# A change to a kernel

A Trainium2 kernel in raw Bass. Each change is traced through the code before it is run; then its result is given, and at the end why.

## The kernel

This version passes the check below.

~~~python
from contextlib import ExitStack
import concourse.bass as bass
from concourse import mybir
F32 = mybir.dt.float32
BF16 = mybir.dt.bfloat16
I32 = mybir.dt.int32
ALU = mybir.AluOpType
ACT = mybir.ActivationFunctionType
P = 128
QUAD = 4
ROWS = P // QUAD
PARTS = 3
def interaction_tower(nc, x_T, ids, ids_looked, looked, gathered, w_pairs, w_dense, b1, w2, b2, w3, out):
    D, B = x_T.shape
    _, TILES, NGATH = ids.shape
    NLOOK = len(looked)
    F = NLOOK + NGATH
    H1, H2 = w2.shape[1] * P, w2.shape[2]
    KT = w_pairs.shape[1]
    M1, M2 = H1 // P, H2 // P
    LAST = TILES - 1
    GROUPS = [g for k in range(KT) if (g := [f for f in range(QUAD * k + 1, min(QUAD * k + QUAD, F) + 1) if f > NLOOK])]
    NG = len(GROUPS)
    QS = P // QUAD
    UNITS = 2
    QU = QS // UNITS
    GBANKS = 3
    NMAX = 2 * P
    EARLY_KT = KT - 2
    EARLY = QUAD * EARLY_KT
    LATE = F - EARLY
    CH = looked[0].shape[0] // 125
    LP = looked[0].shape[0] // CH
    MLP = {1: (0, 2 * P), 2: (2 * P, P), 3: (3 * P, P)}
    mlp_nr = {t: n for n, t in enumerate(sorted(MLP))}
    LOOK_AFTER = {1: 0, 2: 1, 4: 2, 5: 3}
    passes = []
    for t in range(TILES):
        for k in range(NG):
            passes.append(("turn", t, k))
            if t == 0 and k in LOOK_AFTER:
                passes.append(("look", 0, LOOK_AFTER[k]))
    pass_nr = {what: n for n, what in enumerate(passes)}
    assert sum(w == "look" for w, _, _ in passes) == NLOOK
    with ExitStack() as ctx:
        def sb(name, shape, dt=F32):
            return ctx.enter_context(nc.sbuf_tensor(name, shape, dt))
        def psum(name, shape):
            return ctx.enter_context(nc.psum_tensor(name, shape, F32))
        def sem(name):
            return ctx.enter_context(nc.semaphore(name))
        ids_sb = sb("ids_sb", [P, TILES, NGATH], I32)
        rows = sb("rows", [P, TILES, NGATH, D])
        feat = sb("feat", [P, TILES, QS, QUAD, ROWS])
        prod = sb("prod", [P, KT, B])
        xT = sb("xT", [P, B])
        ident = sb("ident", [P, P])
        idl = sb("idl", [P, NLOOK, B], I32)
        rownr = sb("rownr", [P, CH], I32)
        onehot = sb("onehot", [P, 2, CH, B], BF16)
        tab = sb("tab", [P, 2, CH, D])
        rest1 = sb("rest1", [P, 2, CH, D])
        rest2 = sb("rest2", [P, 2, CH, D], BF16)
        wp = sb("wp", [P, KT, H1])
        wd2 = sb("wd2", [P, 2, H1])
        wd = wd2[:, 0, :]
        w2s = sb("w2s", [P, M1, H2])
        w3s = sb("w3s", [P, M2])
        b1s = sb("b1s", [P, M1])
        b2s = sb("b2s", [P, M2])
        h1 = sb("h1", [P, M1, NMAX])
        h2 = sb("h2", [P, M2, NMAX])
        y = sb("y", [1, B])
        turned = psum("turned", [P, 2, 512])
        gram = psum("gram", [P, GBANKS, 512])
        h1p = psum("h1p", [P, 2, 512])
        h2p = psum("h2p", [P, 512])
        ids_in = sem("ids_in")
        idl_in = sem("idl_in")
        tab_in = [sem(f"tab_in_{e}") for e in range(NLOOK)]
        x_in = sem("x_in")
        wd_in = sem("wd_in")
        wp_in = sem("wp_in")
        w2_in = sem("w2_in")
        small_in = sem("small_in")
        rows_in = [[sem(f"rows_in_{t}_{k}") for k in range(NG)] for t in range(TILES)]
        ident_zero = sem("ident_zero")
        ident_ready = sem("ident_ready")
        rownr_ready = sem("rownr_ready")
        pads_zero = sem("pads_zero")
        feat_pad = sem("feat_pad")
        wd_ready = sem("wd_ready")
        dense_feat = sem("dense_feat")
        onehot_ready = sem("onehot_ready")
        rest1_ready = sem("rest1_ready")
        rest2_ready = sem("rest2_ready")
        turn_done = sem("turn_done")
        feat_ready = sem("feat_ready")
        gram_done = sem("gram_done")
        prod_ready = sem("prod_ready")
        prod_ready_act = sem("prod_ready_act")
        h1_done = sem("h1_done")
        h1_ready = sem("h1_ready")
        h2_done = sem("h2_done")
        h2_ready = sem("h2_ready")
        y_done = sem("y_done")
        y_ready = sem("y_ready")
        y_out = sem("y_out")
        def upper(words):
            return words.bitcast(BF16).rearrange("p c (d h) -> p c d h", h=2)[:, :, :, 1]
        block = ctx.enter_context(nc.Block())
        @block.sync
        def _(sp):
            sp.dma_start(ids_sb[:], ids).then_inc(ids_in, 16)
            sp.dma_start(idl[:], ids_looked.rearrange("(o e) s -> o e s", o=1).to_broadcast([P, NLOOK, B])).then_inc(idl_in, 16)
            def load_table(e):
                sp.dma_start(tab[0:LP, e % 2], looked[e].rearrange("(p c) d -> p c d", c=CH)).then_inc(tab_in[e], 16)
            load_table(0)
            sp.dma_start(xT[:], x_T).then_inc(x_in, 16)
            load_table(1)
            sp.dma_start(wd2[:], w_dense).then_inc(wd_in, 16)
            sp.dma_start(wp[:], w_pairs).then_inc(wp_in, 16)
            sp.dma_start(w2s[:], w2).then_inc(w2_in, 16)
            sp.dma_start(b1s[:], b1).then_inc(small_in, 16)
            sp.dma_start(b2s[:], b2).then_inc(small_in, 16)
            sp.dma_start(w3s[:], w3).then_inc(small_in, 16)
            for e in range(2, NLOOK):
                sp.wait_ge(turn_done, pass_nr["look", 0, e - 2] + 1)
                load_table(e)
            sp.wait_ge(y_ready, len(MLP))
            sp.dma_start(out, y[:]).then_inc(y_out, 16)
            sp.wait_ge(y_out, 16)
        @block.gpsimd
        def _(pool):
            nc.gpsimd.memset(ident[:], 0.0).then_inc(ident_zero, 1)
            nc.gpsimd.iota(rownr[:], pattern=[[1, CH]], base=0, channel_multiplier=CH).then_inc(rownr_ready, 1)
            pool.wait_ge(ident_zero, 1)
            nc.gpsimd.affine_select(out=ident[:], in_=ident[:], compare_op=ALU.not_equal, fill=1.0, base=0,
                                    pattern=[[-1, P]], channel_multiplier=1).then_inc(ident_ready, 1)
            pool.wait_ge(ids_in, 16)
            for t in range(TILES):
                for k, group in enumerate(GROUPS):
                    for f in group:
                        g = f - NLOOK - 1
                        pool.indirect_dma_start(
                            out=rows[:, t, g, :], out_offset=None, in_=gathered[g],
                            in_offset=bass.IndirectOffsetOnAxis(ap=ids_sb[:, t, g:g + 1], axis=0),
                        ).then_inc(rows_in[t][k], 16)
        @block.tensor
        def _(pe):
            def bank_free(n):
                if n >= 2:
                    pe.wait_ge(feat_ready, n - 1)
            def turn(t, k):
                n = pass_nr["turn", t, k]
                pe.wait_ge(rows_in[t][k], 16 * len(GROUPS[k]))
                bank_free(n)
                for i, f in enumerate(GROUPS[k]):
                    last = nc.tensor.transpose(turned[:, n % 2, i * P:(i + 1) * P], rows[:, t, f - NLOOK - 1, :],
                                               ident[:])
                last.then_inc(turn_done, 1)
            def look(e):
                n = pass_nr["look", 0, e]
                bank_free(n)
                parts = [upper(tab[0:LP, e % 2]), upper(rest1[0:LP, e % 2]), rest2[0:LP, e % 2]]
                pe.wait_ge(tab_in[e], 16)
                pe.wait_ge(onehot_ready, e + 1)
                for i, part in enumerate(parts):
                    if i:
                        pe.wait_ge((rest1_ready, rest2_ready)[i - 1], e + 1)
                    for c in range(CH):
                        last = nc.tensor.matmul(turned[:, n % 2, :], part[:, c, :], onehot[0:LP, e % 2, c, :],
                                                start=(i == 0 and c == 0), stop=(i == PARTS - 1 and c == CH - 1))
                last.then_inc(turn_done, 1)
            def gram_bank(n):
                if n >= GBANKS:
                    pe.wait_ge(prod_ready, n - GBANKS + 1)
                return n % GBANKS
            def products(t, u, places):
                n = t * UNITS + u
                needed = [nr for (what, tt, k), nr in pass_nr.items()
                          if what == "look" or (tt == t and GROUPS[k][-1] <= places)]
                pe.wait_ge(feat_ready, max(needed) + 1)
                bank = gram_bank(n)
                for q in range(QU):
                    for j in range(QUAD):
                        sample = feat[:, t, u * QU + q, j, :]
                        last = nc.tensor.matmul(gram[j * ROWS:j * ROWS + places, bank, q * places:(q + 1) * places],
                                                sample[:, 0:places], sample[:, 1:places + 1],
                                                start=True, stop=True, tile_position=(0, j * ROWS))
                last.then_inc(gram_done, 1)
            def late_products(u):
                n = TILES * UNITS + u
                pe.wait_ge(feat_ready, len(passes))
                pe.wait_ge(feat_pad, 1)
                bank = gram_bank(n)
                for q in range(QU):
                    four = feat[:, LAST, u * QU + q, :, :]
                    last = nc.tensor.matmul(gram[:, bank, q * QUAD * LATE:(q + 1) * QUAD * LATE],
                                            four.rearrange("p j f -> p (j f)"), four[:, :, EARLY + 1:F + 1],
                                            start=True, stop=True)
                last.then_inc(gram_done, 1)
            def layer1(t, half, ktiles, dense, stop):
                n, (s0, N) = mlp_nr[t], MLP[t]
                if n and dense:
                    pe.wait_ge(h1_ready, M1 * (n - 1) + 2 * half + 2)
                for m in (2 * half, 2 * half + 1):
                    to = h1p[:, half, (m % 2) * NMAX:(m % 2) * NMAX + N]
                    cols = slice(m * P, (m + 1) * P)
                    if dense:
                        last = nc.tensor.matmul(to, wd[:, cols], xT[:, s0:s0 + N], start=(m % 2 == 0), stop=False,
                                                skip_group_check=True)
                    for k in ktiles:
                        K = ROWS * min(QUAD, F - QUAD * k)
                        last = nc.tensor.matmul(to, wp[0:K, k, cols], prod[0:K, k, s0:s0 + N], start=False,
                                                stop=(stop and k == ktiles[-1]), skip_group_check=True)
                if stop:
                    last.then_inc(h1_done, 1)
            def layer2(t):
                n, (s0, N) = mlp_nr[t], MLP[t]
                if n:
                    pe.wait_ge(y_ready, n)
                for m in range(M2):
                    for k in range(M1):
                        if m == 0:
                            pe.wait_ge(h1_ready, M1 * n + k + 1)
                        last = nc.tensor.matmul(h2p[:, m * NMAX:m * NMAX + N], w2s[:, k, m * P:(m + 1) * P],
                                                h1[:, k, 0:N], start=(k == 0), stop=(k == M1 - 1))
                last.then_inc(h2_done, 1)
            def layer3(t):
                n, (s0, N) = mlp_nr[t], MLP[t]
                pe.wait_ge(h2_ready, n + 1)
                for k in range(M2):
                    last = nc.tensor.matmul(h2p[0:1, 0:N], w3s[:, k:k + 1], h2[:, k, 0:N],
                                            start=(k == 0), stop=(k == M2 - 1))
                last.then_inc(y_done, 1)
            def behind(t, k):
                if k < UNITS:
                    products(t, k, F)
                elif t in MLP and k in (2, 3):
                    if mlp_nr[t] == 0 and k == 2:
                        pe.wait_ge(wd_ready, 1)
                        pe.wait_ge(wp_in, 16)
                    pe.wait_ge(prod_ready, (t + 1) * UNITS)
                    layer1(t, k - 2, range(KT), True, True)
                elif t in MLP and k == 4:
                    if mlp_nr[t] == 0:
                        pe.wait_ge(w2_in, 16)
                    layer2(t)
                elif t in MLP and k == 5:
                    layer3(t)
            pe.wait_ge(ident_ready, 1)
            for what, t, k in passes:
                if what == "look":
                    look(k)
                    continue
                turn(t, k)
                if t == 1 and k == 0:
                    pe.wait_ge(dense_feat, 1)
                if t == LAST and GROUPS[k][-1] > EARLY:
                    continue
                if t:
                    behind(t - 1, k)
                if t == LAST and GROUPS[k][-1] == EARLY:
                    for later in range(k + 1, NG):
                        behind(t - 1, later)
                    for u in range(UNITS):
                        products(LAST, u, EARLY)
                    pe.wait_ge(prod_ready, TILES * UNITS)
                    for half in range(2):
                        layer1(LAST, half, range(EARLY_KT), True, False)
            for u in range(UNITS):
                late_products(u)
            pe.wait_ge(prod_ready, (TILES + 1) * UNITS)
            pe.wait_ge(prod_ready_act, UNITS)
            for half in range(2):
                layer1(LAST, half, range(EARLY_KT, KT), False, True)
            layer2(LAST)
            layer3(LAST)
        def copy_late(copy, u, quadrants, done):
            bank = (TILES * UNITS + u) % GBANKS
            for j in quadrants:
                s0 = LAST * P + j * QS + u * QU
                unit = gram[:, bank, 0:QU * QUAD * LATE].rearrange("p (q j g) -> p j g q", j=QUAD, g=LATE)
                for i in range(min(QUAD, LATE)):
                    g = len(range(i, LATE, QUAD))
                    last = copy(prod[i * ROWS:i * ROWS + F, EARLY_KT:EARLY_KT + g, s0:s0 + QU],
                                unit[j * ROWS:j * ROWS + F, j, i:LATE:QUAD, :])
            last.then_inc(done, 1)
        def place(f):
            return feat[:, :, :, :, f].rearrange("p t q j -> p t j q")
        def by_quadrant(columns):
            return columns.rearrange("p (t j q) -> p t j q", j=QUAD, q=QS)
        @block.scalar
        def _(act):
            def copy_turned(t, k):
                n, g = pass_nr["turn", t, k], len(GROUPS[k])
                f0 = GROUPS[k][0]
                act.wait_ge(turn_done, n + 1)
                nc.scalar.copy(feat[:, t, :, :, f0:f0 + g].rearrange("p q j f -> p f j q"),
                               turned[:, n % 2, 0:g * P].rearrange("p (f j q) -> p f j q", j=QUAD, q=QS)
                               ).then_inc(feat_ready, 1)
            def copy_looked(e):
                n = pass_nr["look", 0, e]
                act.wait_ge(turn_done, n + 1)
                nc.scalar.copy(place(e + 1), by_quadrant(turned[:, n % 2, 0:B])).then_inc(feat_ready, 1)
            def relu1(t, half):
                n, (s0, N) = mlp_nr[t], MLP[t]
                act.wait_ge(h1_done, 2 * n + half + 1)
                if n:
                    act.wait_ge(h2_done, n)
                for m in (2 * half, 2 * half + 1):
                    nc.scalar.activation(h1[:, m, 0:N], h1p[:, half, (m % 2) * NMAX:(m % 2) * NMAX + N],
                                         ACT.Relu, bias=b1s[:, m:m + 1]).then_inc(h1_ready, 1)
            def relu2(t):
                n, (s0, N) = mlp_nr[t], MLP[t]
                act.wait_ge(h2_done, n + 1)
                if n:
                    act.wait_ge(y_done, n)
                for m in range(M2):
                    last = nc.scalar.activation(h2[:, m, 0:N], h2p[:, m * NMAX:m * NMAX + N],
                                                ACT.Relu, bias=b2s[:, m:m + 1])
                last.then_inc(h2_ready, 1)
            def copy_y(t):
                n, (s0, N) = mlp_nr[t], MLP[t]
                act.wait_ge(y_done, n + 1)
                nc.scalar.copy(y[:, s0:s0 + N], h2p[0:1, 0:N]).then_inc(y_ready, 1)
            def behind(t, k):
                if t in MLP and k in (2, 3):
                    relu1(t, k - 2)
                elif t in MLP and k == 4:
                    relu2(t)
                elif t in MLP and k == 5:
                    copy_y(t)
            act.wait_ge(x_in, 16)
            nc.scalar.copy(place(0), by_quadrant(xT[:])).then_inc(dense_feat, 1)
            act.wait_ge(small_in, 48)
            for what, t, k in passes:
                if what == "look":
                    copy_looked(k)
                    continue
                copy_turned(t, k)
                if t == LAST and GROUPS[k][-1] > EARLY:
                    continue
                if t:
                    behind(t - 1, k)
                if t == LAST and GROUPS[k][-1] == EARLY:
                    for later in range(k + 1, NG):
                        behind(t - 1, later)
            for u in range(UNITS):
                act.wait_ge(gram_done, TILES * UNITS + u + 1)
                copy_late(nc.scalar.copy, u, (3,), prod_ready_act)
            for half in range(2):
                relu1(LAST, half)
            relu2(LAST)
            copy_y(LAST)
        @block.vector
        def _(dve):
            def build_onehot(e):
                if e >= 2:
                    dve.wait_ge(turn_done, pass_nr["look", 0, e - 2] + 1)
                for c in range(CH):
                    last = nc.vector.tensor_tensor(onehot[0:LP, e % 2, c, :], idl[0:LP, e, :],
                                                   rownr[0:LP, c:c + 1].to_broadcast([LP, B]), ALU.is_equal)
                last.then_inc(onehot_ready, 1)
            def split_table(e):
                dve.wait_ge(tab_in[e], 16)
                whole, rest = tab[0:LP, e % 2], rest1[0:LP, e % 2]
                nc.vector.tensor_tensor(rest, whole, upper(whole), ALU.subtract).then_inc(rest1_ready, 1)
                dve.wait_ge(rest1_ready, e + 1)
                nc.vector.tensor_tensor(rest2[0:LP, e % 2], rest, upper(rest), ALU.subtract).then_inc(rest2_ready, 1)
            dve.wait_ge(idl_in, 16)
            dve.wait_ge(rownr_ready, 1)
            for e in range(NLOOK):
                build_onehot(e)
                split_table(e)
                if e == 1:
                    nc.vector.memset(prod[:], 0.0).then_inc(pads_zero, 1)
                    nc.vector.memset(feat[:, LAST, :, :, F + 1:ROWS], 0.0).then_inc(feat_pad, 1)
            dve.wait_ge(wd_in, 16)
            nc.vector.tensor_tensor(wd, wd, wd2[:, 1, :], ALU.add).then_inc(wd_ready, 1)
            dve.wait_ge(pads_zero, 1)
            for t in range(TILES):
                places = F if t < LAST else EARLY
                for u in range(UNITS):
                    n = t * UNITS + u
                    dve.wait_ge(gram_done, n + 1)
                    unit = gram[:, n % GBANKS, 0:QU * places].rearrange("p (q g) -> p g q", g=places)
                    for j in range(QUAD):
                        s0 = t * P + j * QS + u * QU
                        for i in range(QUAD):
                            g = len(range(i, places, QUAD))
                            last = nc.vector.tensor_copy(prod[i * ROWS:i * ROWS + places, 0:g, s0:s0 + QU],
                                                         unit[j * ROWS:j * ROWS + places, i:places:QUAD, :])
                    last.then_inc(prod_ready, 1)
            for u in range(UNITS):
                dve.wait_ge(gram_done, TILES * UNITS + u + 1)
                copy_late(nc.vector.tensor_copy, u, range(3), prod_ready)
_LOOKED = [3, 6, 13, 17]
_PLACES = _LOOKED + [f for f in range(26) if f not in _LOOKED]
def kernel(**inputs):
    import numpy as _np
    import concourse.bacc as _bacc
    from concourse import mybir as _mybir
    from concourse.bass_utils import run_bass_kernel_spmd as _run
    x, ids, W1 = (_np.asarray(inputs[n]) for n in ("r_dense_features", "ids", "W_top1"))
    W2, W3 = inputs["W_top2"], inputs["W_top3"]
    B, D = x.shape
    F = ids.shape[1]
    NL = len(_LOOKED)
    H1, H2 = W2.shape
    place = {0: 0, **{f + 1: p + 1 for p, f in enumerate(_PLACES)}}
    at, row = [], D
    for a in range(F):
        for b in range(a + 1, F + 1):
            f, g = sorted((place[a], place[b]))
            at.append((32 * ((g - 1) % 4) + f, (g - 1) // 4))
            row += 1
    wp = _np.zeros((P, -(-F // 4), H1), W1.dtype)
    wp[tuple(_np.array(at).T)] = W1[D:row]
    laid_out = {
        "x_T": x.T,
        "ids": ids[:, _PLACES[NL:]].reshape(B // P, P, F - NL).transpose(1, 0, 2),
        "ids_looked": ids[:, _LOOKED].T,
        **{f"tbl_{f}": inputs[f"tbl_{f}"] for f in range(F)},
        "w_pairs": wp,
        "w_dense": _np.stack([W1[:D], W1[row:]], axis=1),
        "b1": _np.asarray(inputs["b_top1"]).reshape(H1 // P, P).T,
        "w2": _np.asarray(W2).reshape(H1 // P, P, H2).transpose(1, 0, 2),
        "b2": _np.asarray(inputs["b_top2"]).reshape(H2 // P, P).T,
        "w3": _np.asarray(W3).reshape(H2 // P, P).T,
    }
    nc = _bacc.Bacc("TRN2", target_bir_lowering=False, num_devices=1)
    arrays, aps = {}, {}
    for name, a in laid_out.items():
        a = _np.ascontiguousarray(a)
        arrays[f"in_{name}"] = a
        aps[name] = nc.dram_tensor(f"in_{name}", a.shape, _mybir.dt.from_np(a.dtype), kind="ExternalInput").ap()
    out = nc.dram_tensor("out", (1, B), F32, kind="ExternalOutput").ap()
    tables = [aps[f"tbl_{f}"] for f in _PLACES]
    interaction_tower(nc, aps["x_T"], aps["ids"], aps["ids_looked"], tables[:NL], tables[NL:], aps["w_pairs"],
                      aps["w_dense"], aps["b1"], aps["w2"], aps["b2"], aps["w3"], out)
    r = _run(nc, [arrays], core_ids=[0])
    return r.results[0]["out"].reshape(B, 1)
~~~

## The check

Each version is built for the chip and then run in the instruction-level simulator with its race detector on. The run must end, and the outputs must be finite and agree with the reference within bounds. A version can fail by a data race, a semaphore race, a deadlock, NaN or inf, wrong values, a read of memory that it has not written, or a refusal by the build. The simulator fills memory that was never written with NaN and refuses most reads of bytes that still belong to an earlier tile.

## Change 1, to the kernel above

~~~diff
--- before.py
+++ after.py
@@ -2,14 +2,12 @@
 import concourse.bass as bass
 from concourse import mybir
 F32 = mybir.dt.float32
-BF16 = mybir.dt.bfloat16
 I32 = mybir.dt.int32
 ALU = mybir.AluOpType
 ACT = mybir.ActivationFunctionType
 P = 128
 QUAD = 4
 ROWS = P // QUAD
-PARTS = 3
 def interaction_tower(nc, x_T, ids, ids_looked, looked, gathered, w_pairs, w_dense, b1, w2, b2, w3, out):
     D, B = x_T.shape
     _, TILES, NGATH = ids.shape
@@ -28,20 +26,24 @@
     NMAX = 2 * P
     EARLY_KT = KT - 2
     EARLY = QUAD * EARLY_KT
-    LATE = F - EARLY
-    CH = looked[0].shape[0] // 125
-    LP = looked[0].shape[0] // CH
-    MLP = {1: (0, 2 * P), 2: (2 * P, P), 3: (3 * P, P)}
-    mlp_nr = {t: n for n, t in enumerate(sorted(MLP))}
-    LOOK_AFTER = {1: 0, 2: 1, 4: 2, 5: 3}
-    passes = []
-    for t in range(TILES):
-        for k in range(NG):
-            passes.append(("turn", t, k))
-            if t == 0 and k in LOOK_AFTER:
-                passes.append(("look", 0, LOOK_AFTER[k]))
-    pass_nr = {what: n for n, what in enumerate(passes)}
-    assert sum(w == "look" for w, _, _ in passes) == NLOOK
+    CH = [-(-table.shape[0] // P) for table in looked]
+    LP = [table.shape[0] // c for table, c in zip(looked, CH)]
+    assert all(c * p == table.shape[0] for table, c, p in zip(looked, CH, LP))
+    MLP = [(0, 2 * P), (2 * P, P), (3 * P, P)]
+    AFTER = {
+        (0, 1): [("look", 0)], (0, 3): [("look", 1)], (0, 5): [("look", 2)],
+        (1, 1): [("look", 3)], (1, 3): [("look", 4)], (1, 4): [("look", 5)],
+        (1, 5): [("products", 0, 0), ("products", 0, 1)],
+        (2, 0): [("products", 1, 0), ("products", 1, 1)],
+        (2, 1): [("layer1", 0, 0)], (2, 2): [("layer1", 0, 1)], (2, 3): [("layer2", 0), ("layer3", 0)],
+        (3, 0): [("products", 2, 0), ("products", 2, 1)],
+        (3, 1): [("layer1", 1, 0), ("layer1", 1, 1)], (3, 2): [("layer2", 1), ("layer3", 1)],
+        (3, 3): [("products", 3, 0), ("products", 3, 1), ("early_layer1", 2)],
+    }
+    order = [step for t in range(TILES) for k in range(NG) for step in [("turn", t, k), *AFTER.get((t, k), [])]]
+    passes = [step for step in order if step[0] in ("turn", "look")]
+    pass_nr = {step: n for n, step in enumerate(passes)}
+    assert sum(step[0] == "look" for step in passes) == NLOOK
     with ExitStack() as ctx:
         def sb(name, shape, dt=F32):
             return ctx.enter_context(nc.sbuf_tensor(name, shape, dt))
@@ -51,16 +53,14 @@
             return ctx.enter_context(nc.semaphore(name))
         ids_sb = sb("ids_sb", [P, TILES, NGATH], I32)
         rows = sb("rows", [P, TILES, NGATH, D])
-        feat = sb("feat", [P, TILES, QS, QUAD, ROWS])
+        feat = sb("feat", [P, B, F + 1])
         prod = sb("prod", [P, KT, B])
         xT = sb("xT", [P, B])
         ident = sb("ident", [P, P])
         idl = sb("idl", [P, NLOOK, B], I32)
-        rownr = sb("rownr", [P, CH], I32)
-        onehot = sb("onehot", [P, 2, CH, B], BF16)
-        tab = sb("tab", [P, 2, CH, D])
-        rest1 = sb("rest1", [P, 2, CH, D])
-        rest2 = sb("rest2", [P, 2, CH, D], BF16)
+        rownr = {c: sb(f"rownr_{c}", [P, c], I32) for c in set(CH)}
+        onehot = sb("onehot", [P, 2, max(CH), B])
+        tab = sb("tab", [P, 2, max(CH), D])
         wp = sb("wp", [P, KT, H1])
         wd2 = sb("wd2", [P, 2, H1])
         wd = wd2[:, 0, :]
@@ -76,7 +76,7 @@
         h1p = psum("h1p", [P, 2, 512])
         h2p = psum("h2p", [P, 512])
         ids_in = sem("ids_in")
-        idl_in = sem("idl_in")
+        idl_in = [sem(f"idl_in_{e}") for e in range(NLOOK)]
         tab_in = [sem(f"tab_in_{e}") for e in range(NLOOK)]
         x_in = sem("x_in")
         wd_in = sem("wd_in")
@@ -88,17 +88,13 @@
         ident_ready = sem("ident_ready")
         rownr_ready = sem("rownr_ready")
         pads_zero = sem("pads_zero")
-        feat_pad = sem("feat_pad")
         wd_ready = sem("wd_ready")
         dense_feat = sem("dense_feat")
         onehot_ready = sem("onehot_ready")
-        rest1_ready = sem("rest1_ready")
-        rest2_ready = sem("rest2_ready")
         turn_done = sem("turn_done")
         feat_ready = sem("feat_ready")
         gram_done = sem("gram_done")
         prod_ready = sem("prod_ready")
-        prod_ready_act = sem("prod_ready_act")
         h1_done = sem("h1_done")
         h1_ready = sem("h1_ready")
         h2_done = sem("h2_done")
@@ -106,26 +102,28 @@
         y_done = sem("y_done")
         y_ready = sem("y_ready")
         y_out = sem("y_out")
-        def upper(words):
-            return words.bitcast(BF16).rearrange("p c (d h) -> p c d h", h=2)[:, :, :, 1]
         block = ctx.enter_context(nc.Block())
         @block.sync
         def _(sp):
             sp.dma_start(ids_sb[:], ids).then_inc(ids_in, 16)
-            sp.dma_start(idl[:], ids_looked.rearrange("(o e) s -> o e s", o=1).to_broadcast([P, NLOOK, B])).then_inc(idl_in, 16)
             def load_table(e):
-                sp.dma_start(tab[0:LP, e % 2], looked[e].rearrange("(p c) d -> p c d", c=CH)).then_inc(tab_in[e], 16)
+                sp.dma_start(idl[0:LP[e], e], ids_looked[e:e + 1].to_broadcast([LP[e], B])).then_inc(idl_in[e], 16)
+                if e >= 2:
+                    sp.wait_ge(turn_done, pass_nr["look", e - 2] + 1)
+                sp.dma_start(tab[0:LP[e], e % 2, 0:CH[e]],
+                             looked[e].rearrange("(p c) d -> p c d", c=CH[e])).then_inc(tab_in[e], 16)
             load_table(0)
             sp.dma_start(xT[:], x_T).then_inc(x_in, 16)
             load_table(1)
+            load_table(2)
             sp.dma_start(wd2[:], w_dense).then_inc(wd_in, 16)
-            sp.dma_start(wp[:], w_pairs).then_inc(wp_in, 16)
-            sp.dma_start(w2s[:], w2).then_inc(w2_in, 16)
             sp.dma_start(b1s[:], b1).then_inc(small_in, 16)
             sp.dma_start(b2s[:], b2).then_inc(small_in, 16)
             sp.dma_start(w3s[:], w3).then_inc(small_in, 16)
-            for e in range(2, NLOOK):
-                sp.wait_ge(turn_done, pass_nr["look", 0, e - 2] + 1)
+            load_table(3)
+            sp.dma_start(wp[:], w_pairs).then_inc(wp_in, 16)
+            sp.dma_start(w2s[:], w2).then_inc(w2_in, 16)
+            for e in range(4, NLOOK):
                 load_table(e)
             sp.wait_ge(y_ready, len(MLP))
             sp.dma_start(out, y[:]).then_inc(y_out, 16)
@@ -133,7 +131,8 @@
         @block.gpsimd
         def _(pool):
             nc.gpsimd.memset(ident[:], 0.0).then_inc(ident_zero, 1)
-            nc.gpsimd.iota(rownr[:], pattern=[[1, CH]], base=0, channel_multiplier=CH).then_inc(rownr_ready, 1)
+            for c, numbers in rownr.items():
+                nc.gpsimd.iota(numbers[:], pattern=[[1, c]], base=0, channel_multiplier=c).then_inc(rownr_ready, 1)
             pool.wait_ge(ident_zero, 1)
             nc.gpsimd.affine_select(out=ident[:], in_=ident[:], compare_op=ALU.not_equal, fill=1.0, base=0,
                                     pattern=[[-1, P]], channel_multiplier=1).then_inc(ident_ready, 1)
@@ -160,48 +159,38 @@
                                                ident[:])
                 last.then_inc(turn_done, 1)
             def look(e):
-                n = pass_nr["look", 0, e]
+                n = pass_nr["look", e]
                 bank_free(n)
-                parts = [upper(tab[0:LP, e % 2]), upper(rest1[0:LP, e % 2]), rest2[0:LP, e % 2]]
                 pe.wait_ge(tab_in[e], 16)
                 pe.wait_ge(onehot_ready, e + 1)
-                for i, part in enumerate(parts):
-                    if i:
-                        pe.wait_ge((rest1_ready, rest2_ready)[i - 1], e + 1)
-                    for c in range(CH):
-                        last = nc.tensor.matmul(turned[:, n % 2, :], part[:, c, :], onehot[0:LP, e % 2, c, :],
-                                                start=(i == 0 and c == 0), stop=(i == PARTS - 1 and c == CH - 1))
+                for c in range(CH[e]):
+                    last = nc.tensor.matmul(turned[:, n % 2, :], tab[0:LP[e], e % 2, c, :],
+                                            onehot[0:LP[e], e % 2, c, :], start=(c == 0), stop=(c == CH[e] - 1))
                 last.then_inc(turn_done, 1)
             def gram_bank(n):
                 if n >= GBANKS:
                     pe.wait_ge(prod_ready, n - GBANKS + 1)
                 return n % GBANKS
-            def products(t, u, places):
-                n = t * UNITS + u
-                needed = [nr for (what, tt, k), nr in pass_nr.items()
-                          if what == "look" or (tt == t and GROUPS[k][-1] <= places)]
+            def products(t, u, late=False):
+                n = t * UNITS + u + late * UNITS
+                below, first = (EARLY if t == LAST and not late else F), (EARLY + 1 if late else 1)
+                needed = [nr for step, nr in pass_nr.items()
+                          if step[0] == "look" or (step[1] == t and GROUPS[step[2]][-1] <= below)]
                 pe.wait_ge(feat_ready, max(needed) + 1)
-                bank = gram_bank(n)
+                if n >= GBANKS:
+                    pe.wait_ge(prod_ready, n - GBANKS + 1)
+                g = below + 1 - first
                 for q in range(QU):
                     for j in range(QUAD):
-                        sample = feat[:, t, u * QU + q, j, :]
-                        last = nc.tensor.matmul(gram[j * ROWS:j * ROWS + places, bank, q * places:(q + 1) * places],
-                                                sample[:, 0:places], sample[:, 1:places + 1],
+                        s = t * P + j * QS + u * QU + q
+                        last = nc.tensor.matmul(gram[j * ROWS:j * ROWS + below, n % GBANKS, q * g:(q + 1) * g],
+                                                feat[:, s, 0:below], feat[:, s, first:below + 1],
                                                 start=True, stop=True, tile_position=(0, j * ROWS))
                 last.then_inc(gram_done, 1)
-            def late_products(u):
-                n = TILES * UNITS + u
-                pe.wait_ge(feat_ready, len(passes))
-                pe.wait_ge(feat_pad, 1)
-                bank = gram_bank(n)
-                for q in range(QU):
-                    four = feat[:, LAST, u * QU + q, :, :]
-                    last = nc.tensor.matmul(gram[:, bank, q * QUAD * LATE:(q + 1) * QUAD * LATE],
-                                            four.rearrange("p j f -> p (j f)"), four[:, :, EARLY + 1:F + 1],
-                                            start=True, stop=True)
-                last.then_inc(gram_done, 1)
-            def layer1(t, half, ktiles, dense, stop):
-                n, (s0, N) = mlp_nr[t], MLP[t]
+            def layer1(n, half, ktiles, dense=True, stop=True):
+                s0, N = MLP[n]
+                tiles = (s0 + N) // P
+                pe.wait_ge(prod_ready, tiles * UNITS if ktiles[-1] < KT - 1 or tiles < TILES else (TILES + 1) * UNITS)
                 if n and dense:
                     pe.wait_ge(h1_ready, M1 * (n - 1) + 2 * half + 2)
                 for m in (2 * half, 2 * half + 1):
@@ -216,8 +205,8 @@
                                                 stop=(stop and k == ktiles[-1]), skip_group_check=True)
                 if stop:
                     last.then_inc(h1_done, 1)
-            def layer2(t):
-                n, (s0, N) = mlp_nr[t], MLP[t]
+            def layer2(n):
+                s0, N = MLP[n]
                 if n:
                     pe.wait_ge(y_ready, n)
                 for m in range(M2):
@@ -227,93 +216,65 @@
                         last = nc.tensor.matmul(h2p[:, m * NMAX:m * NMAX + N], w2s[:, k, m * P:(m + 1) * P],
                                                 h1[:, k, 0:N], start=(k == 0), stop=(k == M1 - 1))
                 last.then_inc(h2_done, 1)
-            def layer3(t):
-                n, (s0, N) = mlp_nr[t], MLP[t]
+            def layer3(n):
+                s0, N = MLP[n]
                 pe.wait_ge(h2_ready, n + 1)
                 for k in range(M2):
                     last = nc.tensor.matmul(h2p[0:1, 0:N], w3s[:, k:k + 1], h2[:, k, 0:N],
                                             start=(k == 0), stop=(k == M2 - 1))
                 last.then_inc(y_done, 1)
-            def behind(t, k):
-                if k < UNITS:
-                    products(t, k, F)
-                elif t in MLP and k in (2, 3):
-                    if mlp_nr[t] == 0 and k == 2:
+            pe.wait_ge(ident_ready, 1)
+            for what, *at in order:
+                if what == "turn":
+                    turn(*at)
+                elif what == "look":
+                    look(*at)
+                elif what == "products":
+                    if at == [0, 0]:
+                        pe.wait_ge(dense_feat, 1)
+                    products(*at)
+                elif what == "layer1":
+                    if at == [0, 0]:
                         pe.wait_ge(wd_ready, 1)
                         pe.wait_ge(wp_in, 16)
-                    pe.wait_ge(prod_ready, (t + 1) * UNITS)
-                    layer1(t, k - 2, range(KT), True, True)
-                elif t in MLP and k == 4:
-                    if mlp_nr[t] == 0:
+                    layer1(*at, range(KT))
+                elif what == "early_layer1":
+                    for half in range(2):
+                        layer1(*at, half, range(EARLY_KT), stop=False)
+                elif what == "layer2":
+                    if at == [0]:
                         pe.wait_ge(w2_in, 16)
-                    layer2(t)
-                elif t in MLP and k == 5:
-                    layer3(t)
-            pe.wait_ge(ident_ready, 1)
-            for what, t, k in passes:
-                if what == "look":
-                    look(k)
-                    continue
-                turn(t, k)
-                if t == 1 and k == 0:
-                    pe.wait_ge(dense_feat, 1)
-                if t == LAST and GROUPS[k][-1] > EARLY:
-                    continue
-                if t:
-                    behind(t - 1, k)
-                if t == LAST and GROUPS[k][-1] == EARLY:
-                    for later in range(k + 1, NG):
-                        behind(t - 1, later)
-                    for u in range(UNITS):
-                        products(LAST, u, EARLY)
-                    pe.wait_ge(prod_ready, TILES * UNITS)
-                    for half in range(2):
-                        layer1(LAST, half, range(EARLY_KT), True, False)
+                    layer2(*at)
+                elif what == "layer3":
+                    layer3(*at)
+            end = len(MLP) - 1
             for u in range(UNITS):
-                late_products(u)
-            pe.wait_ge(prod_ready, (TILES + 1) * UNITS)
-            pe.wait_ge(prod_ready_act, UNITS)
+                products(LAST, u, late=True)
             for half in range(2):
-                layer1(LAST, half, range(EARLY_KT, KT), False, True)
-            layer2(LAST)
-            layer3(LAST)
-        def copy_late(copy, u, quadrants, done):
-            bank = (TILES * UNITS + u) % GBANKS
-            for j in quadrants:
-                s0 = LAST * P + j * QS + u * QU
-                unit = gram[:, bank, 0:QU * QUAD * LATE].rearrange("p (q j g) -> p j g q", j=QUAD, g=LATE)
-                for i in range(min(QUAD, LATE)):
-                    g = len(range(i, LATE, QUAD))
-                    last = copy(prod[i * ROWS:i * ROWS + F, EARLY_KT:EARLY_KT + g, s0:s0 + QU],
-                                unit[j * ROWS:j * ROWS + F, j, i:LATE:QUAD, :])
-            last.then_inc(done, 1)
-        def place(f):
-            return feat[:, :, :, :, f].rearrange("p t q j -> p t j q")
-        def by_quadrant(columns):
-            return columns.rearrange("p (t j q) -> p t j q", j=QUAD, q=QS)
+                layer1(end, half, range(EARLY_KT, KT), dense=False)
+            layer2(end)
+            layer3(end)
         @block.scalar
         def _(act):
             def copy_turned(t, k):
-                n, g = pass_nr["turn", t, k], len(GROUPS[k])
-                f0 = GROUPS[k][0]
+                n, g, f0 = pass_nr["turn", t, k], len(GROUPS[k]), GROUPS[k][0]
                 act.wait_ge(turn_done, n + 1)
-                nc.scalar.copy(feat[:, t, :, :, f0:f0 + g].rearrange("p q j f -> p f j q"),
-                               turned[:, n % 2, 0:g * P].rearrange("p (f j q) -> p f j q", j=QUAD, q=QS)
-                               ).then_inc(feat_ready, 1)
+                nc.scalar.copy(feat[:, t * P:(t + 1) * P, f0:f0 + g].rearrange("p s f -> p f s"),
+                               turned[:, n % 2, 0:g * P].rearrange("p (f s) -> p f s", s=P)).then_inc(feat_ready, 1)
             def copy_looked(e):
-                n = pass_nr["look", 0, e]
+                n = pass_nr["look", e]
                 act.wait_ge(turn_done, n + 1)
-                nc.scalar.copy(place(e + 1), by_quadrant(turned[:, n % 2, 0:B])).then_inc(feat_ready, 1)
-            def relu1(t, half):
-                n, (s0, N) = mlp_nr[t], MLP[t]
+                nc.scalar.copy(feat[:, :, e + 1], turned[:, n % 2, 0:B]).then_inc(feat_ready, 1)
+            def relu1(n, half):
+                s0, N = MLP[n]
                 act.wait_ge(h1_done, 2 * n + half + 1)
                 if n:
                     act.wait_ge(h2_done, n)
                 for m in (2 * half, 2 * half + 1):
                     nc.scalar.activation(h1[:, m, 0:N], h1p[:, half, (m % 2) * NMAX:(m % 2) * NMAX + N],
                                          ACT.Relu, bias=b1s[:, m:m + 1]).then_inc(h1_ready, 1)
-            def relu2(t):
-                n, (s0, N) = mlp_nr[t], MLP[t]
+            def relu2(n):
+                s0, N = MLP[n]
                 act.wait_ge(h2_done, n + 1)
                 if n:
                     act.wait_ge(y_done, n)
@@ -321,82 +282,68 @@
                     last = nc.scalar.activation(h2[:, m, 0:N], h2p[:, m * NMAX:m * NMAX + N],
                                                 ACT.Relu, bias=b2s[:, m:m + 1])
                 last.then_inc(h2_ready, 1)
-            def copy_y(t):
-                n, (s0, N) = mlp_nr[t], MLP[t]
+            def copy_y(n):
+                s0, N = MLP[n]
                 act.wait_ge(y_done, n + 1)
                 nc.scalar.copy(y[:, s0:s0 + N], h2p[0:1, 0:N]).then_inc(y_ready, 1)
-            def behind(t, k):
-                if t in MLP and k in (2, 3):
-                    relu1(t, k - 2)
-                elif t in MLP and k == 4:
-                    relu2(t)
-                elif t in MLP and k == 5:
-                    copy_y(t)
             act.wait_ge(x_in, 16)
-            nc.scalar.copy(place(0), by_quadrant(xT[:])).then_inc(dense_feat, 1)
-            act.wait_ge(small_in, 48)
-            for what, t, k in passes:
-                if what == "look":
-                    copy_looked(k)
-                    continue
-                copy_turned(t, k)
-                if t == LAST and GROUPS[k][-1] > EARLY:
-                    continue
-                if t:
-                    behind(t - 1, k)
-                if t == LAST and GROUPS[k][-1] == EARLY:
-                    for later in range(k + 1, NG):
-                        behind(t - 1, later)
-            for u in range(UNITS):
-                act.wait_ge(gram_done, TILES * UNITS + u + 1)
-                copy_late(nc.scalar.copy, u, (3,), prod_ready_act)
+            nc.scalar.copy(feat[:, :, 0], xT[:]).then_inc(dense_feat, 1)
+            for what, *at in order:
+                if what == "turn":
+                    copy_turned(*at)
+                elif what == "look":
+                    copy_looked(*at)
+                elif what == "layer1":
+                    if at == [0, 0]:
+                        act.wait_ge(small_in, 48)
+                    relu1(*at)
+                elif what == "layer2":
+                    relu2(*at)
+                elif what == "layer3":
+                    copy_y(*at)
+            end = len(MLP) - 1
             for half in range(2):
-                relu1(LAST, half)
-            relu2(LAST)
-            copy_y(LAST)
+                relu1(end, half)
+            relu2(end)
+            copy_y(end)
         @block.vector
         def _(dve):
             def build_onehot(e):
+                dve.wait_ge(idl_in[e], 16)
                 if e >= 2:
-                    dve.wait_ge(turn_done, pass_nr["look", 0, e - 2] + 1)
-                for c in range(CH):
-                    last = nc.vector.tensor_tensor(onehot[0:LP, e % 2, c, :], idl[0:LP, e, :],
-                                                   rownr[0:LP, c:c + 1].to_broadcast([LP, B]), ALU.is_equal)
+                    dve.wait_ge(turn_done, pass_nr["look", e - 2] + 1)
+                for c in range(CH[e]):
+                    last = nc.vector.tensor_tensor(onehot[0:LP[e], e % 2, c, :], idl[0:LP[e], e, :],
+                                                   rownr[CH[e]][0:LP[e], c:c + 1].to_broadcast([LP[e], B]),
+                                                   ALU.is_equal)
                 last.then_inc(onehot_ready, 1)
-            def split_table(e):
-                dve.wait_ge(tab_in[e], 16)
-                whole, rest = tab[0:LP, e % 2], rest1[0:LP, e % 2]
-                nc.vector.tensor_tensor(rest, whole, upper(whole), ALU.subtract).then_inc(rest1_ready, 1)
-                dve.wait_ge(rest1_ready, e + 1)
-                nc.vector.tensor_tensor(rest2[0:LP, e % 2], rest, upper(rest), ALU.subtract).then_inc(rest2_ready, 1)
-            dve.wait_ge(idl_in, 16)
-            dve.wait_ge(rownr_ready, 1)
+            def lay_out(t, u, late=False):
+                n = t * UNITS + u + late * UNITS
+                below, first = (EARLY if t == LAST and not late else F), (EARLY + 1 if late else 1)
+                columns, kt0 = below + 1 - first, (first - 1) // QUAD
+                dve.wait_ge(gram_done, n + 1)
+                unit = gram[:, n % GBANKS, 0:QU * columns].rearrange("p (q g) -> p g q", g=columns)
+                for j in range(QUAD):
+                    s0 = t * P + j * QS + u * QU
+                    for i in range(min(QUAD, columns)):
+                        g = len(range(i, columns, QUAD))
+                        last = nc.vector.tensor_copy(prod[i * ROWS:i * ROWS + below, kt0:kt0 + g, s0:s0 + QU],
+                                                     unit[j * ROWS:j * ROWS + below, i:columns:QUAD, :])
+                last.then_inc(prod_ready, 1)
+            dve.wait_ge(rownr_ready, len(rownr))
             for e in range(NLOOK):
                 build_onehot(e)
-                split_table(e)
                 if e == 1:
                     nc.vector.memset(prod[:], 0.0).then_inc(pads_zero, 1)
-                    nc.vector.memset(feat[:, LAST, :, :, F + 1:ROWS], 0.0).then_inc(feat_pad, 1)
             dve.wait_ge(wd_in, 16)
             nc.vector.tensor_tensor(wd, wd, wd2[:, 1, :], ALU.add).then_inc(wd_ready, 1)
             dve.wait_ge(pads_zero, 1)
             for t in range(TILES):
-                places = F if t < LAST else EARLY
                 for u in range(UNITS):
-                    n = t * UNITS + u
-                    dve.wait_ge(gram_done, n + 1)
-                    unit = gram[:, n % GBANKS, 0:QU * places].rearrange("p (q g) -> p g q", g=places)
-                    for j in range(QUAD):
-                        s0 = t * P + j * QS + u * QU
-                        for i in range(QUAD):
-                            g = len(range(i, places, QUAD))
-                            last = nc.vector.tensor_copy(prod[i * ROWS:i * ROWS + places, 0:g, s0:s0 + QU],
-                                                         unit[j * ROWS:j * ROWS + places, i:places:QUAD, :])
-                    last.then_inc(prod_ready, 1)
+                    lay_out(t, u)
             for u in range(UNITS):
-                dve.wait_ge(gram_done, TILES * UNITS + u + 1)
-                copy_late(nc.vector.tensor_copy, u, range(3), prod_ready)
-_LOOKED = [3, 6, 13, 17]
+                lay_out(LAST, u, late=True)
+_LOOKED = [3, 6, 13, 17, 19, 25]
 _PLACES = _LOOKED + [f for f in range(26) if f not in _LOOKED]
 def kernel(**inputs):
     import numpy as _np
~~~

### Trace

1. The diff, in order.
- Constants: `BF16` and `PARTS` go. `CH` and `LP` become per-table lists with an assert. `MLP` becomes a list. `AFTER`, `order` and `passes` give the schedule.
- SBUF: `feat` is [P, B, F+1], `onehot` is fp32 with `max(CH)`, `rest1` and `rest2` go, and `rownr` is a dict.
- Semaphores: `idl_in` becomes one per table. `feat_pad`, `rest1_ready`, `rest2_ready` and `prod_ready_act` go.
- SP: `load_table` loads ids, waits, then loads the table. The weight loads move.
- Pool: one iota per distinct `CH`.
- PE: fp32 `look`, `products` with `late`, and layers indexed by n.
- ACT: copies into the new `feat`; `copy_late` goes.
- DVE: `build_onehot` per table, and `lay_out` takes every gram copy.
- Host: `_LOOKED` has 6 entries.

2. Shapes. B=512 and D=128 follow from MLP ranges and the [P, P] transpose. F=26, NLOOK=6, NGATH=20, KT=7, EARLY_KT=5, EARLY=20, QS=32, QU=16. GROUPS are 7-8, 9-12, 13-16, 17-20, 21-24 and 25-26, so NG=6 and every k in `AFTER` exists. `g = f - NLOOK - 1` runs 0 to 19, inside `gathered`.

3. Pass numbers. Tile 0: turns 0, 1, look0=2, turns 3, 4, look1=5, turns 6, 7, look2=8. Tile 1: turns 9, 10, look3=11, turns 12, 13, look4=14, turn 15, look5=16, turn 17. Tile 2 is 18-23 and tile 3 is 24-29. Six looks satisfy the assert. PE and ACT both walk `order`, so `turn_done` and `feat_ready` count alike.

4. Can SP block something it has yet to load? `load_table(2)` waits `turn_done` 3, which is look0. Look0 needs ids, x (ACT begins with `x_in`), `tab_in[0]` and `idl_in[0]`, all issued earlier. `small_in` is now waited only before `relu1(0,0)`. `load_table(3)` waits 6 (look1), needing table 1. Tables 4 and 5 wait 9 and 12 (look2, look3), whose tables were issued before them. wp and w2 come after table 3 and are needed first in tile 2. No cycle.

5. Slot reuse of `tab` and `onehot`. DVE no longer reads `tab`, so `turn_done` of look e-2 covers its only reader. `build_onehot(e)` waits the same count, and `onehot_ready` e+1 plus `tab_in[e]` precede each look. The TensorE page states matmuls complete in program order, so the increment on the last one covers the rest.

6. Is the one-hot lookup right? Table row p*CH+c sits at partition p, chunk c. The iota gives c + p*CH with the matching multiplier, and DVE waits `len(rownr)` increments. Each idl row is broadcast only to LP partitions, and only those are read. Both inputs are int32 at partition 0, the output is fp32. The matmul is fp32 by fp32 with K=LP and N=512, within the 512-column, one-bank limit. With fp32 operands the lookup needs no bf16 split.

7. Are the two turned banks safe? Pass n waits `feat_ready` n-1, meaning pass n-2 is copied. Pass 2 waits 1, pass 14 waits 13, pass 29 waits 28. Closed by `bank_free`.

8. `products`. (0,u) runs after pass 17; its needed maximum is look5=16, so it waits 17. (1,u) waits 18, (2,u) 24, (3,u) early 28, late 30, each already issued. Dense place 0 is covered by `dense_feat`. Regular output is 16*26=416 columns, early 320, late 16*6=96. Outputs begin at 32j with 26 or 20 partitions, matching `tile_position`. `s` equals the sample whose column `prod` receives.

9. Gram banks: n is 0 to 7, then `late*UNITS` makes 8 and 9. n=3 waits `prod_ready` 1, n=6 waits 4, n=9 waits 7, releasing the copy three units back. DVE follows the same order, so PE never writes a bank that DVE reads.

10. Does `lay_out` leave unwritten or wrong rows? Early: columns=20, kt0=0, g=5 for each i, rows 0-19. Late: first=21, kt0=5, columns=6, g=2,2,1,1, rows 0-25. Feature 21 lands at quadrant 0, K tile 5, as the host's `(g-1)//4` expects. Rows 20-31 of early tiles and padding rows hold zeros from the memset, ordered by `pads_zero`. Removal of `feat_pad` is harmless: `feat` no longer has pad columns.

11. `layer1` waits: n=0 waits 4, n=1 waits 6, early n=2 waits 8, late n=2 waits 10, since `ktiles[-1]`=6 and tiles=4. All ten increments now come from DVE, which replaces `prod_ready_act`. Early work reads K tiles 0-4 while late copies write 5 and 6. The PSUM group in `h1p` stays open without another start in those banks.

12. MLP recycling. `layer1(1,half)` waits `h1_ready` 2, 4; early n=2 waits 6, 8. `layer2(0)` waits `h1_ready` up to 4, produced by ACT after turns 19 and 20, already issued. `layer3` waits `h2_ready`; `layer2(1)` waits `y_ready` 1. `relu1(1)` waits `h2_done` 1 and `relu2(1)` waits `y_done` 1. ACT reaches each after the same turn as PE. No deadlock.

13. Operand layouts: ACT writes "p f s" from turned "p (f s)", equal shapes [128,g,128]. `feat[:, :, e+1]` takes 512 columns. `*at` is a list, so `at == [0, 0]` matches.

14. Space with `max(CH)`=8: rows 40960, feat 55296, onehot 32768, tab 8192, prod and wp 28672, idl 12288, the rest about 19.3 KB, near 197.5 KB. The old total was near 203 KB on the same basis. The Trainium skill's SBUF page gives about 208 KiB usable, 212992 bytes. Each chunk costs 5120 bytes, so up to 10 or 11 chunks fit. The row counts of tables 19 and 25 are not printed; about 1500 rows or more would overflow, and an uneven count would trip the assert.

15. Weighing: every wait closes. The riskiest new access is the DMA over `tab[.., e % 2]`, closed by `sp.wait_ge(turn_done, pass_nr["look", e - 2] + 1)`. The remaining doubt is the two unseen table sizes. The forecast is a pass.

Verdict before the run: it passes the check (chance of passing: 86 in 100).

### Result

The version passed the check.

## Why change 1 passed

A near version deadlocked:

~~~text
DeadlockException: Deadlock detected!
simulate(): machine quiescent with 13 timeline(s) still parked — deadlock:
  Core 0: ACT waits for SP, SP waits for PE, PE waits for ACT.
  Core 0: ACT is stuck at I-1344 (EventSemaphore, just before kernel.py:262): small_in (Sem117) is 0 and must be >= 48. SP I-62 (DMACopy, kernel.py:120) would add 16, but comes 2 instructions after I-60, where SP is stuck; 2 more instructions would add to it.
  Core 0: SP is stuck at I-60 (DMACopy, kernel.py:113): turn_done (Sem149) is 2 and must be >= 3. PE I-349 (Matmult, kernel.py:167) would add 1, but comes 8 instructions after I-341, where PE is stuck; 27 more instructions would add to it.
[cut]
~~~

From that version to this one:

~~~diff
--- before.py
+++ after.py
@@ -289,5 +289,4 @@
             act.wait_ge(x_in, 16)
             nc.scalar.copy(feat[:, :, 0], xT[:]).then_inc(dense_feat, 1)
-            act.wait_ge(small_in, 48)
             for what, *at in order:
                 if what == "turn":
@@ -296,4 +295,6 @@
                     copy_looked(*at)
                 elif what == "layer1":
+                    if at == [0, 0]:
+                        act.wait_ge(small_in, 48)
                     relu1(*at)
                 elif what == "layer2":
~~~

It holds because ACT does not wait for the small weights before its first copies. SP now reaches `load_table(2)` before the `b1s`, `b2s` and `w3s` loads, and that call blocks on `sp.wait_ge(turn_done, pass_nr["look", e - 2] + 1)`. With look 0 at pass 2, that means `turn_done` 3. PE's look 0 first runs `bank_free(2)`, which needs `feat_ready` 1, the copy of pass 0 by ACT. So ACT must copy before `small_in` can reach 48. The passing version waits for it only at `if at == [0, 0]:` under `layer1`, after turn (2, 1), which is pass 19. SP's later table waits are met by looks 0 to 3, at passes 2, 5, 8 and 11.

The near version has `act.wait_ge(small_in, 48)` in front of the loop. Its message shows the whole ring: ACT holds with `small_in` 0, SP holds with `turn_done` 2 against 3, and the `small_in` loads lie behind SP's stop. PE waits for ACT, likely at `bank_free` for look 0, since passes 0 and 1 are done and no copy is. The deciding rule comes from code and message: a queue issues nothing behind a wait that cannot be met.

On a chip. No chip run of this version is shown, and a pass in the simulator leaves that open.

The trace in hindsight. The forecast was right. Step 4 decided it: it noted that `small_in` is "now waited only before `relu1(0,0)`" and followed SP's table waits to looks that can run. Step 7 supplies the `feat_ready` link. Step 15 names the `tab` slot wait as riskiest, and the near version's ring does pass through it.

Step 14 rests on a guess, 8 chunks, and on unprinted row counts. Its 197.5 KB sum recounts to 197,504 bytes with 8 chunks, and 5,120 bytes per chunk is right. The pass settles that the tables fit and that the assert on `CH` and `LP` holds.

To carry over. When a blocking wait is moved ahead of other loads on one DMA-issuing queue, list every load now behind it. For each, check that no engine needed to satisfy that wait first waits for that load.
